# A change to a kernel

A Trainium2 kernel in Tile. Each change is traced through the code before it is run; then its result is given, and at the end why.

## The inputs

From the reference program:

~~~python
kernel_name = 'mk_adj_resnorm_d1_adj_64_67bb22'
def setup_inputs(seed: int = 0):
    np.random.seed(seed)
    _w = jnp.asarray
    def _rec_inputs():
        import jax
        import jax.numpy as jnp
        _gk = jax.random.key(seed)
        x = -0.000929 + 1 * jax.random.normal(jax.random.fold_in(_gk, 1), (8, 2048, 64), jnp.float32)
        _w = (1.0 + jnp.arange(2048, dtype=jnp.float32)) ** -0.5
        _w = _w / _w.mean()
        _pij = jnp.clip(0.00390625 * _w[:, None] * _w[None, :], 0.0, 1.0)
        _a = jax.random.uniform(jax.random.fold_in(_gk, 2), (2048, 2048)) < _pij
        adj = _a.astype(jnp.int32)
        return x, adj
    x, adj = _rec_inputs()
    def _L0_gnn_setup():
        import jax, jax.numpy as jnp
        import numpy as np
        NEG = -1e+16
        LN_EPS = 1e-05
        def _gat_layer(h, mask, b):
            scores = jnp.einsum('...nd,...md->...nm', h, h)
            scores = jnp.where(mask, scores, NEG)
            attn = jax.nn.softmax(scores, axis=-1)
            return jnp.einsum('...nm,...md->...nd', attn, h) + b
        key = jax.random.key(seed)
        ks = jax.random.split(key, 6)
        B, N, C, H, D = (8, 2048, 64, 4, 64)
        x = jax.random.normal(ks[0], (B, N, C), dtype=jnp.float32)
        graph = jax.random.randint(ks[1], (N, N), 0, 2, dtype=jnp.int32)
        bnd_h = float(np.sqrt(6.0 / (C + D)))
        Wh = jax.random.uniform(ks[2], (H, D, C), jnp.float32, -bnd_h, bnd_h)
        bh = jnp.zeros((H, D), jnp.float32)
        bnd_o = float(np.sqrt(6.0 / (H * D + D)))
        Wo = jax.random.uniform(ks[3], (D, H * D), jnp.float32, -bnd_o, bnd_o)
        bo = jnp.zeros((D,), jnp.float32)
        gamma = jnp.ones((D,), jnp.float32)
        beta = jnp.zeros((D,), jnp.float32)
        return {'x': x, 'graph': graph, 'Wh': Wh, 'bh': bh, 'Wo': Wo, 'bo': bo, 'gamma': gamma, 'beta': beta}
    _L0_gnn_all = _L0_gnn_setup()
    _L0_gnn_in = {k: v for k, v in _L0_gnn_all.items() if k in ('Wh', 'bh', 'Wo', 'bo', 'gamma', 'beta', )}
    del _L0_gnn_all
    return {
        "x": x,
        "adj": adj,
        "L0_gnn_Wh": _L0_gnn_in["Wh"],
        "L0_gnn_bh": _L0_gnn_in["bh"],
        "L0_gnn_Wo": _L0_gnn_in["Wo"],
        "L0_gnn_bo": _L0_gnn_in["bo"],
        "L0_gnn_gamma": _L0_gnn_in["gamma"],
        "L0_gnn_beta": _L0_gnn_in["beta"],
    }
~~~

## The kernel

This version passes the check below. Parts that the changes do not touch are left out, as marked.

~~~python
from contextlib import ExitStack
import math
import concourse.bass as bass
import concourse.tile as tile
from concourse import mybir
from concourse.masks import make_identity
from concourse._compat import with_exitstack
F32 = mybir.dt.float32
I32 = mybir.dt.int32
BF16 = mybir.dt.bfloat16
AF = mybir.ActivationFunctionType
OP = mybir.AluOpType
AX = mybir.AxisListType
NEG = -1e16
EPS = 1e-5
SLOPE = 0.2
FMAX = 3.4028234663852886e38
BIG = 1e16
# ... lines 19 to 21 left out
LOG_LOW = -63.0
@with_exitstack
def general_kernel(ctx: ExitStack, tc: tile.TileContext, x, adj, Wh, bh, Wo, bo, gamma, beta, out):
    nc = tc.nc
    B, N, C = x.shape
    H, D, _ = Wh.shape
    P = 128
    NB = N // P
    GI = 2
    GR = GI * P
    NG = NB // GI
    HP = H // 2
    HALF = N // 2
    const = ctx.enter_context(tc.tile_pool(name="const", bufs=1))
    big = ctx.enter_context(tc.tile_pool(name="big", bufs=1))
    epool = ctx.enter_context(tc.tile_pool(name="epool", bufs=4 * GI))
    work = ctx.enter_context(tc.tile_pool(name="work", bufs=1))
    small = ctx.enter_context(tc.tile_pool(name="small", bufs=8))
    psum = ctx.enter_context(tc.tile_pool(name="psum", bufs=2, space=bass.MemoryType.PSUM))
    def slot(dtype, name):
        return epool.tile([P, N], dtype, tag="e", name=name)
    def bank(name):
        return psum.tile([P, 512], F32, tag="t", name=name)
    turn = [0]
    def evacuate(dst, src):
        turn[0] += 1
        if turn[0] % 2:
            nc.scalar.copy(dst, src)
        else:
            nc.vector.tensor_copy(dst, src)
    ident = const.tile([P, P], F32, name="ident")
    make_identity(nc, ident)
    whT = const.tile([P, H * D], F32, name="whT")
    woT = const.tile([P, HP, D], F32, name="woT")
    bh2 = const.tile([P, HP], F32, name="bh2")
    bo2 = const.tile([P, 1], F32, name="bo2")
    gam = const.tile([P, D], F32, name="gam")
    bet = const.tile([P, D], F32, name="bet")
    mhalf = const.tile([P, 2 * GI], F32, name="mhalf")
    nc.gpsimd.memset(mhalf, -0.5)
    xT = {}
    def load_x(bp):
        st = slot(F32, f"x{bp}").rearrange("p (c b d) -> p c b d", b=2, d=C)
        for b2 in range(2):
            nc.sync.dma_start(out=st[:, :, b2, :], in_=x[2 * bp + b2].rearrange("(c p) d -> p c d", p=P))
        return st
    def transpose_x(bp, st):
        xT[bp] = big.tile([P, N], F32, tag="xT", name=f"xT{bp}", bufs=2)
        for c in range(N // 512):
            p = bank(f"px{bp}_{c}")
            for k in range(4):
                nc.tensor.transpose(p[:, k * P:(k + 1) * P],
                                    st[:, 4 * c + k].rearrange("p b d -> p (b d)"), ident)
            evacuate(xT[bp][:, c * 512:(c + 1) * 512], p)
    x0 = load_x(0)
    ws = slot(F32, "ws")
    wst = ws[:, :2 * HP * C].rearrange("p (q r c) -> p q r c", q=HP, r=2)
# ... lines 79 to 82 left out
    with nc.allow_non_contiguous_dma(reason="a few hundred bytes of parameters"):
# ... lines 84 to 86 left out
    nc.gpsimd.dma_start(out=gam, in_=gamma.partition_broadcast(P))
    nc.gpsimd.dma_start(out=bet, in_=beta.partition_broadcast(P))
    pw = bank("pw")
    for q in range(HP):
        nc.tensor.transpose(pw[:, q * P:(q + 1) * P], wst[:, q].rearrange("p r c -> p (r c)"), ident)
        nc.tensor.transpose(pw[:, 256 + q * D:256 + (q + 1) * D], wos[:, q * P:(q + 1) * P], ident[:D, :D])
    nc.vector.tensor_copy(whT, pw[:, :H * D])
    nc.vector.tensor_copy(woT.rearrange("p q d -> p (q d)"), pw[:, 256:256 + HP * D])
    hNs = [big.tile([P, NB, 3, D], F32, name=f"hN{k}") for k in range(2)]
    h2N = big.tile([P, NB, 3, D], F32, name="h2N")
    h2T = big.tile([P, N], F32, name="h2T")
    for t in hNs + [h2N]:
        nc.gpsimd.memset(t[:, :, 1, :], 1.0)
    bias = {}
    def load_mask(r):
        st = slot(I32, f"adj{r}")
        nc.sync.dma_start(out=st, in_=adj[r * P:(r + 1) * P, :])
        diag = st[:, r * P:(r + 1) * P]
        nc.vector.tensor_tensor(diag, diag, ident, OP.add)
        bias[r] = const.tile([P, N], BF16, name=f"bias{r}")
        nc.gpsimd.tensor_scalar(bias[r], st, 0.0, NEG, OP.is_le, OP.mult)
    class Unit:
        def __init__(self, n, bp, b2, hp):
            self.n, self.bp, self.b2, self.hp = n, bp, b2, hp
            self.second = hp is None
            self.E = {}
        def prepare(self):
            if self.second:
                self.hT, self.hN = h2T, h2N
                return
            if self.bp not in xT:
                transpose_x(self.bp, x0)
            n, rows = self.n, slice(self.b2 * C, (self.b2 + 1) * C)
            w = whT[rows, self.hp * P:(self.hp + 1) * P]
            xt = xT[self.bp]
            self.hT = big.tile([P, N], F32, tag="hT", name=f"hT{n}")
            for c in range(N // 512):
                p = bank(f"ph{n}_{c}")
                nc.tensor.matmul(p, w, xt[rows, c * 512:(c + 1) * 512], start=True, stop=True)
                evacuate(self.hT[:, c * 512:(c + 1) * 512], p)
            self.hN = hNs[n % 2]
            for c in range(NB // 4):
                p = bank(f"pn{n}_{c}")
                for k in range(4):
                    m = 4 * c + k
                    nc.tensor.matmul(p[:, k * P:(k + 1) * P], xt[rows, m * P:(m + 1) * P], w,
                                     start=True, stop=True)
                pv = p.rearrange("p (m j d) -> p m j d", m=4, j=2)
                for j in range(2):
                    evacuate(self.hN[:, 4 * c:4 * c + 4, 2 * j, :], pv[:, :, j, :])
        def scores(self, g, step):
            n = self.n
            i, half = divmod(step, 2)
            r = g * GI + i
            if half == 0:
                if r not in bias:
                    load_mask(r)
                for j in range(2):
                    self.E[g, i, j] = (slot(F32, f"e{n}_{g}_{i}_{j}"),
                                       small.tile([P, 2], F32, tag="mx", name=f"mx{n}_{g}_{i}_{j}"))
            ps = [psum.tile([P, HALF], F32, tag="s", name=f"s{n}_{g}_{step}_{j}") for j in range(2)]
            for c in range(HALF // 512):
                for j in range(2):
                    rows = slice(j * D, (j + 1) * D)
                    c0 = half * HALF + c * 512
                    nc.tensor.matmul(ps[j][:, c * 512:(c + 1) * 512], self.hT[rows, r * P:(r + 1) * P],
                                     self.hT[rows, c0:c0 + 512], start=True, stop=True)
            cols = slice(half * HALF, (half + 1) * HALF)
            for j in range(2):
                e, mx = self.E[g, i, j]
                nc.vector.tensor_tensor_reduce(
                    out=e[:, cols], in0=ps[j], in1=bias[r][:, cols], scale=-1.0,
                    scalar=mx[:, 0:1] if half else FMAX, op0=OP.add, op1=OP.min,
                    accum_out=mx[:, half:half + 1])
                if half:
                    nc.scalar.activation(e, e, AF.Exp, bias=mx[:, 1:2], scale=-1.0)
        def values(self, g, between):
            n = self.n
            O = [psum.tile([P, GR], F32, tag=f"o{j}", name=f"o{n}_{g}_{j}", bufs=1) for j in range(2)]
            def turned(m):
                p = bank(f"pt{n}_{g}_{m}")
                for j in range(2):
                    for i in range(GI):
                        k = (j * GI + i) * P
                        nc.tensor.transpose(p[:, k:k + P], self.E[g, i, j][0][:, m * P:(m + 1) * P], ident)
                t = work.tile([P, 512], F32, tag="et", name=f"et{n}_{g}_{m}", bufs=2)
                if m % 8 in (1, 4, 7):
                    nc.vector.tensor_copy(t, p)
                else:
                    nc.scalar.copy(t, p)
                return t
            t = None
            for m in range(NB):
# ... lines 180 to 183 left out
                ahead = turned(m + 1) if m + 1 < NB else None
                for j in range(2):
                    nc.tensor.matmul(O[j], self.hN[:, m, j:j + 2, :].rearrange("p a d -> p (a d)"),
                                     t[:, j * GR:(j + 1) * GR], start=(m == 0), stop=(m == NB - 1))
# ... lines 188 to 192 left out
            rz = work.tile([P, GR], F32, tag="rz", name=f"rz{n}_{g}")
            z = work.tile([P, GR], F32, tag="z", name=f"z{n}_{g}")
            nc.vector.reciprocal(rz[lo], O[0][hi])
            nc.vector.reciprocal(rz[hi], O[1][lo])
            nc.vector.tensor_mul(z[lo], O[0][lo], rz[lo])
            nc.vector.tensor_mul(z[hi], O[1][hi], rz[hi])
            b = bo2 if self.second else bh2[:, self.hp:self.hp + 1]
            nc.vector.tensor_scalar(z, z, b, None, OP.add)
            nc.vector.scalar_tensor_tensor(z, z, SLOPE, z, OP.mult, OP.max)
            return lambda: self.finish(g, z) if self.second else self.project(g, z)
        def project(self, g, z):
            p = bank(f"pp{self.n}_{g}")
            w = woT[:, self.hp, :]
            rows = slice(self.b2 * D, (self.b2 + 1) * D)
            nc.tensor.matmul(p[rows, :GR], w, z, start=True, stop=True)
            for i in range(GI):
                nc.tensor.matmul(p[:, GR + i * D:GR + (i + 1) * D], z[:, i * P:(i + 1) * P], w,
                                 start=True, stop=True)
            hT = h2T[rows, g * GR:(g + 1) * GR]
            hN = h2N[:, g * GI:(g + 1) * GI, 2 * self.b2, :]
            pn = p[:, GR:GR + GI * D].rearrange("p (i d) -> p i d", i=GI)
            if self.hp == 0:
                nc.vector.tensor_copy(hT, p[rows, :GR])
                nc.vector.tensor_copy(hN, pn)
            else:
                nc.vector.tensor_add(hT, hT, p[rows, :GR])
                nc.vector.tensor_add(hN, hN, pn)
        def finish(self, g, z):
            n, K = self.n, 2 * GI
            p = bank(f"pf{n}_{g}")
            for i in range(GI):
                nc.tensor.transpose(p[:, i * P:(i + 1) * P], z[:, i * P:(i + 1) * P], ident)
                r = (g * GI + i) * P
                nc.tensor.transpose(p[:, GR + i * P:GR + (i + 1) * P], xT[self.bp][:, r:r + P], ident)
            rows = p.rearrange("p (s k d) -> p s k d", s=2, d=D)
            y = work.tile([P, K, D], F32, tag="y", name=f"y{n}_{g}", bufs=2)
            def norm(src, tag):
                st = small.tile([P, 4, K], F32, tag="st", name=f"st{n}_{g}_{tag}", bufs=2)
                sq = work.tile([P, K, D], F32, tag="rz", name=f"sq{n}_{g}_{tag}")
                nc.vector.tensor_reduce(st[:, 0, :], src, AX.X, OP.add)
                nc.vector.tensor_scalar(st[:, 0, :], st[:, 0, :], 1.0 / D, None, OP.mult)
                nc.vector.tensor_tensor(y, src, st[:, 0, :].unsqueeze(2).to_broadcast([P, K, D]), OP.subtract)
                nc.vector.tensor_mul(sq, y, y)
                nc.vector.tensor_reduce(st[:, 1, :], sq, AX.X, OP.add)
                nc.vector.tensor_scalar(st[:, 2, :], st[:, 1, :], 1.0 / D, EPS, OP.mult, OP.add)
                nc.gpsimd.tensor_tensor(st[:, 3, :], st[:, 2, :], mhalf, OP.pow)
                nc.vector.tensor_mul(y, y, st[:, 3, :].unsqueeze(2).to_broadcast([P, K, D]))
            norm(rows[:, 0], 0)
            nc.vector.tensor_mul(y, y, gam.unsqueeze(1).to_broadcast([P, K, D]))
            nc.vector.tensor_add(y, y, bet.unsqueeze(1).to_broadcast([P, K, D]))
            nc.vector.tensor_add(y, y, rows[:, 1])
            norm(y, 1)
            yv = y.rearrange("p (i b) d -> p i b d", b=2)
            for b2 in range(2):
                nc.sync.dma_start(
                    out=out[2 * self.bp + b2, g * GR:(g + 1) * GR, :].rearrange("(i p) d -> p i d", p=P),
                    in_=yv[:, :, b2, :])
    units = []
    for bp in range(B // 2):
        for b2 in range(2):
            for hp in range(HP):
                units.append(Unit(len(units), bp, b2, hp))
        units.append(Unit(len(units), bp, 0, None))
    todo = [(u, g) for u in units for g in range(NG)]
    started = False
    rest = None
    xst = None
    for k, (u, g) in enumerate(todo):
        if not started:
            if rest is not None:
                rest()
                rest = None
            if g == 0:
                u.prepare()
            for s in range(2 * GI):
                u.scores(g, s)
        v, gv = todo[k + 1] if k + 1 < len(todo) else (None, 0)
        started = v is not None and not (v.second and gv == 0)
        if started and gv == 0:
            v.prepare()
        if u.second and u.bp + 1 < B // 2:
            if g == NG - 5:
                xst = load_x(u.bp + 1)
            if g == NG - 3:
                transpose_x(u.bp + 1, xst)
        def between(s):
            nonlocal rest
            if started:
                v.scores(gv, s)
            if s == 1 and rest is not None:
                rest()
                rest = None
        rest = u.values(g, between)
    rest()
@with_exitstack
def fast_kernel(ctx: ExitStack, tc: tile.TileContext, x, adj, Wh, bh, Wo, bo, gamma, beta, out, flag):
    nc = tc.nc
    B, N, C = x.shape
    H, D, _ = Wh.shape
    P = 128
    NB = N // P
    W = 512
    NC = N // W
    CB = W // P
# ... lines 297 to 307 stand in the diff
    def slot(shape, dtype, name):
        return epool.tile(shape, dtype, tag="e", name=name)
# ... lines 310 to 329 stand in the diff
    woT = const.tile([P, HP, D], F32, name="woT")
    bhb = const.tile([P, H * D], F32, name="bhb")
# ... lines 332 to 339 stand in the diff
        for h in range(2):
            st = slot([P, NB // 2, 2, C], F32, f"x{bp}_{h}")
            for b2 in range(2):
                nc.sync.dma_start(out=st[:, :, b2, :],
                                  in_=x[2 * bp + b2, h * N // 2:(h + 1) * N // 2].rearrange("(c p) d -> p c d", p=P))
            sts.append(st)
        return sts
    def transpose_x(bp, sts, h):
        if h == 0:
            xT[bp] = big.tile([P, N], F32, tag="xT", name=f"xT{bp}", bufs=1)
        p = spsum(f"px{bp}_{h}")
        for k in range(NB // 2):
            nc.tensor.transpose(p[:, k * P:(k + 1) * P], sts[h][:, k].rearrange("p b d -> p (b d)"), ident)
        nc.scalar.copy(xT[bp][:, h * 1024:(h + 1) * 1024], p)
    x0 = load_x(0)
    ws = slot([P, 1024], F32, "ws")
    wst = ws[:, :2 * HP * C].rearrange("p (q r c) -> p q r c", q=HP, r=2)
    for r in range(2):
        nc.scalar.dma_start(out=wst[:, :, r, :], in_=Wh.rearrange("(q e) d c -> (e d) q c", e=2))
    wos = ws[:D, 512:512 + H * D]
    nc.scalar.dma_start(out=wos, in_=Wo)
    nc.gpsimd.dma_start(out=bhb, in_=bh.rearrange("h d -> (h d)").partition_broadcast(P))
    for r in range(2):
        nc.gpsimd.dma_start(out=bob[:, r, :], in_=bo.partition_broadcast(P))
# ... lines 364 to 393 stand in the diff
    nc.vector.tensor_copy(whT, pw[:, :H * D])
    nc.vector.tensor_copy(woT.rearrange("p q d -> p (q d)"), pw[:, 256:256 + HP * D])
    h2T = {}
    class Unit:
# ... lines 398 to 404 stand in the diff
                if self.second:
                    self.hT = h2T[self.bp]
                    return
                if h == 0:
                    self.hT = big.tile([P, N], F32, tag="hT", name=f"hT{n}")
                rows = slice(self.b2 * C, (self.b2 + 1) * C)
                p = spsum(f"ph{n}_{h}")
                for q in range(2):
                    nc.tensor.matmul(p[:, q * W:(q + 1) * W], whT[rows, self.hp * P:(self.hp + 1) * P],
                                     xT[self.bp][rows, (2 * h + q) * W:(2 * h + q + 1) * W], start=True, stop=True)
                nc.scalar.copy(self.hT[:, h * 1024:(h + 1) * 1024], p)
                return
            if h == 0:
                self.hN = big.tile([P, NB, P], F32, tag="hN", name=f"hN{n}")
            p = spsum(f"pn{n}_{h}")
            for k in range(NB // 2):
                m = h * NB // 2 + k
                nc.tensor.transpose(p[:, k * P:(k + 1) * P], self.hT[:, m * P:(m + 1) * P], ident)
            b = bob.rearrange("p r d -> p (r d)") if self.second else bhb[:, self.hp * P:(self.hp + 1) * P]
            nc.vector.tensor_add(self.hN[:, h * NB // 2:(h + 1) * NB // 2, :], p.rearrange("p (m d) -> p m d", d=P),
                                 b.unsqueeze(1).to_broadcast([P, NB // 2, P]))
        def scores(self, c, m):
            ps = spsum(f"s{self.n}_{c}_{m}")
            for j in range(2):
                rows = slice(j * D, (j + 1) * D)
                nc.tensor.matmul(ps[:, j * W:(j + 1) * W], self.hT[rows, m * P:(m + 1) * P],
                                 self.hT[rows, c * W:(c + 1) * W], start=True, stop=True)
            e = slot([P, 2, W], F32, f"e{self.n}_{c}_{m}")
            nc.vector.tensor_tensor(e, ps.rearrange("p (j i) -> p j i", j=2),
                                    mask[c][:, m, :].unsqueeze(1).to_broadcast([P, 2, W]), OP.subtract)
            nc.scalar.activation(e, e, AF.Exp, bias=shifts[:, 1:2] if self.second else shifts[:, 0:1], scale=1.0)
# ... lines 436 to 498 stand in the diff
                rows = slice(self.b2 * D, (self.b2 + 1) * D)
                nc.tensor.matmul(p[rows, :], woT[:, self.hp, :], z, start=True, stop=True)
                dst = h2T[self.bp][rows, c * W:(c + 1) * W]
                if self.hp == 0:
                    nc.scalar.copy(dst, p[rows, :])
                else:
# ... lines 505 to 544 stand in the diff
        order += firsts[:1]
        if bp and bp < B // 2 - 1:
            order.append((bp - 1, 0, None))
        order += firsts[1:]
    order += [(B // 2 - 2, 0, None), (B // 2 - 1, 0, None)]
    units = [Unit(n, *o) for n, o in enumerate(order)]
    PER = NB // BATCH
    periods = [(u, c, q) for u in units for c in range(NC) for q in range(PER)]
    total = len(periods)
# ... lines 554 to 580 stand in the diff
        now = []
# ... lines 582 to 626 stand in the diff
    nc.sync.dma_start(out=flag, in_=fl)
def gat_kernel(tc: tile.TileContext, x, adj, Wh, bh, Wo, bo, gamma, beta, out):
    nc = tc.nc
    with tc.tile_pool(name="flags", bufs=1, space=bass.MemoryType.DRAM) as pool:
        flag = pool.tile([1, 1], I32, name="flag")
        with tc.manual_schedule():
            fast_kernel(tc, x, adj, Wh, bh, Wo, bo, gamma, beta, out, flag)
        again = nc.values_load(flag, min_val=0, max_val=1)
        with tc.If(again > 0):
            general_kernel(tc, x, adj, Wh, bh, Wo, bo, gamma, beta, out)
_INS = ["x", "adj", "L0_gnn_Wh", "L0_gnn_bh", "L0_gnn_Wo", "L0_gnn_bo", "L0_gnn_gamma", "L0_gnn_beta"]
_OUTS = [((8, 2048, 64), "float32")]
def kernel(**inputs):
    import numpy as _np
    import concourse.bacc as _bacc
    import concourse.tile as _tile
    from concourse import mybir as _mybir
    from concourse.bass_utils import run_bass_kernel_spmd as _run
    nc = _bacc.Bacc("TRN2", target_bir_lowering=False, num_devices=1)
    arrays, args = {}, []
    for name in _INS:
        a = _np.ascontiguousarray(inputs[name])
        arrays[f"in_{name}_dram"] = a
        args.append(nc.dram_tensor(f"in_{name}_dram", a.shape, _mybir.dt.from_np(a.dtype), kind="ExternalInput").ap())
    for i, (shape, dtype) in enumerate(_OUTS):
        dt = _mybir.dt.from_np(_np.dtype(dtype))
        args.append(nc.dram_tensor(f"out_{i}_dram", shape, dt, kind="ExternalOutput").ap())
    with _tile.TileContext(nc) as tc:
        gat_kernel(tc, *args)
    r = _run(nc, [arrays], core_ids=[0])
    got = tuple(r.results[0][f"out_{i}_dram"] for i in range(len(_OUTS)))
    return got[0]
~~~

## The check

Each version is built for the chip and then run in the instruction-level simulator with its race detector on. The run must end, and the outputs must be finite and agree with the reference within bounds. A version can fail by a data race, a semaphore race, a deadlock, NaN or inf, wrong values, a read of memory that it has not written, or a refusal by the build. The simulator fills memory that was never written with NaN and refuses most reads of bytes that still belong to an earlier tile. Tile gives a tile its slot at its first write; tiles of one tag take their slots in the order in which the code first writes them, while other ready work may be reordered; a deadlock over slots is found when the kernel is built.

## Change 1, to the kernel above

~~~diff
--- before.py
+++ after.py
@@ -297,11 +297,12 @@
     HP = H // 2
     BATCH = 4
     K = 2 * CB
+    DIRECT = 3
     const = ctx.enter_context(tc.tile_pool(name="const", bufs=1))
     big = ctx.enter_context(tc.tile_pool(name="big", bufs=2))
-    epool = ctx.enter_context(tc.tile_pool(name="epool", bufs=12))
+    epool = ctx.enter_context(tc.tile_pool(name="epool", bufs=13))
     accs = ctx.enter_context(tc.tile_pool(name="accs", bufs=2))
-    work = ctx.enter_context(tc.tile_pool(name="work", bufs=6))
+    work = ctx.enter_context(tc.tile_pool(name="work", bufs=7))
     small = ctx.enter_context(tc.tile_pool(name="small", bufs=4))
     psum = ctx.enter_context(tc.tile_pool(name="psum", bufs=3, space=bass.MemoryType.PSUM))
     dram = ctx.enter_context(tc.tile_pool(name="scratch", bufs=4, space=bass.MemoryType.DRAM))
@@ -310,20 +311,28 @@
     def spsum(name, dtype=F32):
         n = 2 * W * 4 // mybir.dt.size(dtype)
         return psum.tile([P, n], dtype, tag="s", name=name)
-    def tpsum(name):
-        return psum.tile([P, W], F32, tag="t", name=name, bufs=1)
+    def opsum(name):
+        return psum.tile([P, W], F32, tag="o", name=name, bufs=2)
     def wtile(name):
         return work.tile([P, W], F32, tag="w", name=name)
     ident = const.tile([P, P], F32, name="ident")
     make_identity(nc, ident)
     identb = const.tile([P, P], BF16, name="identb")
     nc.vector.tensor_copy(identb, ident)
-    ones = const.tile([P, D], F32, name="ones")
+    identi = const.tile([P, P], I32, name="identi")
+    nc.vector.tensor_copy(identi, ident)
+    centre = const.tile([P, 2, D], F32, name="centre")
+    nc.vector.tensor_scalar(centre.rearrange("p r d -> p (r d)"), ident, 1.0, None, OP.mult)
+    for r in range(2):
+        half = centre[r * D:(r + 1) * D, r, :]
+        nc.vector.tensor_scalar(half, half, -1.0 / D, None, OP.add)
+    ones = const.tile([P, 32], F32, name="ones")
     nc.gpsimd.memset(ones, 1.0)
-    shifts = const.tile([P, 3], F32, name="shifts")
+    shifts = const.tile([P, 4], F32, name="shifts")
     nc.gpsimd.memset(shifts[:, 0:1], -SHIFT1)
     nc.gpsimd.memset(shifts[:, 1:2], -SHIFT2)
     nc.gpsimd.memset(shifts[:, 2:3], BIG)
+    nc.gpsimd.memset(shifts[:, 3:4], EPS)
     mhalf = const.tile([P, K], F32, name="mhalf")
     nc.gpsimd.memset(mhalf, -0.5)
     whT = const.tile([P, H * D], F32, name="whT")
@@ -332,8 +341,9 @@
     bob = const.tile([P, 2, D], F32, name="bob")
     gam = const.tile([P, D], F32, name="gam")
     bet = const.tile([P, D], F32, name="bet")
-    stat = const.tile([P, 2, 8], F32, name="stat")
-    nc.gpsimd.memset(stat, 0.0)
+    chunks = (B // 2) * (2 * HP + 1) * NC
+    zall = const.tile([P, chunks, 8], F32, name="zall")
+    rall = const.tile([P, chunks, 8], F32, name="rall")
     xT = {}
     def load_x(bp):
         sts = []
@@ -364,30 +374,27 @@
     nc.gpsimd.dma_start(out=gam, in_=gamma.partition_broadcast(P))
     nc.gpsimd.dma_start(out=bet, in_=beta.partition_broadcast(P))
     mask = [const.tile([P, NB, W], BF16, name=f"mask{c}") for c in range(NC)]
-    def load_adj(r, h):
-        st = slot([P, N // 2], I32, f"adj{r}_{h}")
-        nc.sync.dma_start(out=st, in_=adj[r * P:(r + 1) * P, h * N // 2:(h + 1) * N // 2])
+    def load_adj(c, g):
+        st = slot([P, CB, 2 * P], I32, f"adj{c}_{g}")
+        nc.sync.dma_start(out=st, in_=adj[c * W:(c + 1) * W, g * 2 * P:(g + 1) * 2 * P].rearrange("(r p) m -> p r m", p=P))
         return st
-    def build_mask(r, h, st):
-        if r // (NB // 2) == h:
-            c0 = r * P - h * N // 2
-            nc.vector.tensor_tensor(st[:, c0:c0 + P], st[:, c0:c0 + P], ident, OP.add)
-        m = slot([P, N // 2], BF16, f"mrow{r}_{h}")
-        if h == 0:
-            nc.scalar.activation(m, st, AF.Relu, bias=shifts[:, 2:3], scale=-BIG)
-        else:
-            nc.vector.tensor_scalar(m, st, 0.0, BIG, OP.is_le, OP.mult)
-        p = spsum(f"pm{r}_{h}", BF16)
-        for k in range(NB // 2):
-            nc.tensor.transpose(p[:, k * P:(k + 1) * P], m[:, k * P:(k + 1) * P], identb)
-        c, i0 = divmod(r * P, W)
-        dst = mask[c][:, h * NB // 2:(h + 1) * NB // 2, i0:i0 + P]
-        src = p[:, :NB // 2 * P].rearrange("p (m i) -> p m i", i=P)
-        if h == 0:
-            nc.vector.tensor_copy(dst, src)
-        else:
-            nc.scalar.copy(dst, src)
-    pw = tpsum("pw")
+    def mask_rows(c, g, st):
+        if g // 2 == c:
+            for k in range(2):
+                r = 2 * (g % 2) + k
+                d = st[:, r, k * P:(k + 1) * P]
+                nc.gpsimd.tensor_tensor(d, d, identi, OP.add)
+        m = slot([P, CB, 2 * P], BF16, f"mrow{c}_{g}")
+        nc.scalar.activation(m, st, AF.Relu, bias=shifts[:, 2:3], scale=-BIG)
+        return m
+    def mask_turn(c, g, m):
+        p = spsum(f"pm{c}_{g}", BF16)
+        for k in range(2):
+            for r in range(CB):
+                i = (k * CB + r) * P
+                nc.tensor.transpose(p[:, i:i + P], m[:, r, k * P:(k + 1) * P], identb)
+        nc.vector.tensor_copy(mask[c][:, 2 * g:2 * g + 2, :], p[:, :2 * W].rearrange("p (k i) -> p k i", k=2))
+    pw = opsum("pw")
     for q in range(HP):
         nc.tensor.transpose(pw[:, q * P:(q + 1) * P], wst[:, q].rearrange("p r c -> p (r c)"), ident)
         nc.tensor.transpose(pw[:, 256 + q * D:256 + (q + 1) * D], wos[:, q * P:(q + 1) * P], ident[:D, :D])
@@ -398,7 +405,7 @@
         def __init__(self, n, bp, b2, hp):
             self.n, self.bp, self.b2, self.hp = n, bp, b2, hp
             self.second = hp is None
-            self.osb, self.rz, self.acc, self.accd, self.O = {}, {}, {}, {}, {}
+            self.terms, self.zt, self.z, self.O = {}, {}, {}, {}
         def prepare(self, part):
             n, h = self.n, part % 2
             if part < 2:
@@ -436,63 +443,60 @@
             return e
         def values(self, c, m, e):
             if m == 0:
-                self.O[c] = psum.tile([P, W], F32, tag="o", name=f"o{self.n}_{c}", bufs=1)
+                self.O[c] = opsum(f"o{self.n}_{c}")
             for j in range(2):
                 nc.tensor.matmul(self.O[c][j * D:(j + 1) * D, :], self.hN[:, m, j * D:(j + 1) * D], e[:, j, :],
                                  start=(m == 0), stop=(m == NB - 1))
-        def add_up(self, c, es):
-            first = c not in self.acc
-            if first:
-                self.acc[c] = accs.tile([P, 2, W], F32, tag="acc", name=f"acc{self.n}_{c}")
-                self.accd[c] = [es[3]]
-                nc.gpsimd.tensor_tensor(self.acc[c], es[0], es[1], OP.add)
-                nc.gpsimd.tensor_tensor(self.acc[c], self.acc[c], es[2], OP.add)
-                return
-            for e in es[:3]:
-                nc.gpsimd.tensor_tensor(self.acc[c], self.acc[c], e, OP.add)
-            if len(self.accd[c]) == 1:
-                held = self.accd[c][0]
-                t = accs.tile([P, 2, W], F32, tag="accd", name=f"accd{self.n}_{c}", bufs=1)
-                nc.vector.tensor_tensor(t, held, es[3], OP.add)
-                self.accd[c] = [t, 2]
+        def add_up(self, c, m, e):
+            if m == 0:
+                self.terms[c] = [e]
+            elif m == 1:
+                acc = accs.tile([P, 2, W], F32, tag="acc", name=f"acc{self.n}_{c}")
+                nc.gpsimd.tensor_tensor(acc, self.terms[c][0], e, OP.add)
+                self.terms[c] = [acc]
+            elif m < NB - DIRECT:
+                acc = self.terms[c][0]
+                nc.gpsimd.tensor_tensor(acc, acc, e, OP.add)
             else:
-                t = self.accd[c][0]
-                nc.vector.tensor_tensor(t, t, es[3], OP.add)
-                self.accd[c][1] += 1
-        def finish0(self, c):
-            self.osb[c] = wtile(f"osb{self.n}_{c}")
-            nc.scalar.copy(self.osb[c], self.O[c])
-            nc.vector.tensor_tensor(self.acc[c], self.acc[c], self.accd[c][0], OP.add)
-        def finish1(self, c):
+                self.terms[c].append(e)
+        def sums(self, c):
             n = self.n
-            pz = tpsum(f"pz{n}_{c}")
+            pz = spsum(f"pz{n}_{c}")
+            terms = self.terms.pop(c)
+            half = len(terms) // 2
+            for k in range(half):
+                for s in range(2):
+                    for j in range(2):
+                        q = (2 * s + j) * 32
+                        nc.tensor.matmul(pz[q:q + 32, :W], ones, terms[s * half + k][:, j, :],
+                                         start=(k == 0), stop=(k == half - 1), tile_position=(0, q))
+            zsb = wtile(f"zsb{n}_{c}")
+            nc.scalar.copy(zsb, pz[:, :W])
+            zt = small.tile([P, 2, 8], F32, tag="zt", name=f"zt{n}_{c}")
+            with nc.allow_non_contiguous_dma(reason="2 KB"):
+                for s in range(2):
+                    for j in range(2):
+                        q = (2 * s + j) * 32
+                        nc.sync.dma_start(out=zt[j * D:(j + 1) * D, s, :],
+                                          in_=zsb[q:q + 1, :].rearrange("o (p k) -> o p k", k=8))
+            o5 = wtile(f"o5{n}_{c}")
+            nc.scalar.mul(o5, self.O[c], SLOPE)
+            nc.vector.tensor_tensor(self.O[c], self.O[c], o5, OP.max)
+            self.zt[c] = zt
+        def invert(self, c):
+            n = self.n
+            k = n * NC + c
+            nc.vector.tensor_reduce(zall[:, k, :], self.zt.pop(c).rearrange("p s k -> p k s"), AX.X, OP.add)
+            nc.vector.reciprocal(rall[:, k, :], zall[:, k, :])
+            rd = dram.tile([2, W], F32, tag="rd", name=f"rd{n}_{c}")
+            nc.sync.dma_start(out=rd.rearrange("j (p k) -> (j p) k", k=8), in_=rall[:, k, :])
+            self.z[c] = wtile(f"z{n}_{c}")
             for j in range(2):
-                nc.tensor.matmul(pz[j * D:(j + 1) * D, :], ones, self.acc[c][:, j, :], start=True, stop=True)
-            zsb = wtile(f"zsb{n}_{c}")
-            nc.scalar.copy(zsb, pz)
-            self.zt = small.tile([P, 8], F32, tag="zt", name=f"zt{n}_{c}")
-            with nc.allow_non_contiguous_dma(reason="2 KB"):
-                for j in range(2):
-                    nc.sync.dma_start(out=self.zt[j * D:(j + 1) * D, :],
-                                      in_=zsb[j * D:j * D + 1, :].rearrange("o (p k) -> o p k", k=8))
-        def finish2(self, c):
-            n = self.n
-            rt = small.tile([P, 8], F32, tag="rt", name=f"rt{n}_{c}")
-            nc.vector.reciprocal(rt, self.zt)
-            nc.vector.tensor_tensor(stat[:, 0, :], stat[:, 0, :], self.zt, OP.add)
-            nc.vector.tensor_tensor(stat[:, 1, :], stat[:, 1, :], rt, OP.add)
-            rd = dram.tile([2, W], F32, tag="rd", name=f"rd{n}_{c}")
-            nc.sync.dma_start(out=rd.rearrange("j (p k) -> (j p) k", k=8), in_=rt)
-            self.rz[c] = wtile(f"rz{n}_{c}")
-            for j in range(2):
-                nc.sync.dma_start(out=self.rz[c][j * D:(j + 1) * D, :], in_=rd[j].partition_broadcast(D))
-        def finish3(self, c):
-            z = self.osb[c]
-            nc.vector.tensor_tensor(z, z, self.rz[c], OP.mult)
-            nc.vector.scalar_tensor_tensor(z, z, SLOPE, z, OP.mult, OP.max)
-        def finish4(self, c):
-            n, z = self.n, self.osb[c]
-            p = tpsum(f"pp{n}_{c}")
+                nc.sync.dma_start(out=self.z[c][j * D:(j + 1) * D, :], in_=rd[j].partition_broadcast(D))
+        def scale(self, c):
+            nc.vector.tensor_tensor(self.z[c], self.O[c], self.z[c], OP.mult)
+        def project(self, c):
+            z, p = self.z[c], self.O[c]
             if not self.second:
                 if self.bp not in h2T:
                     h2T[self.bp] = big.tile([P, N], F32, tag="h2T", name=f"h2T{self.bp}")
@@ -505,40 +509,43 @@
                     nc.vector.tensor_add(dst, dst, p[rows, :])
                 return
             for i in range(CB):
-                nc.tensor.transpose(p[:, i * P:(i + 1) * P], z[:, i * P:(i + 1) * P], ident)
-            rows = p.rearrange("p (k d) -> p k d", d=D)
-            self.y = wtile(f"y{n}_{c}")
-            self.norm(c, rows, 0)
-        def finish5(self, c):
-            if not self.second:
-                return
-            y = self.y.rearrange("p (k d) -> p k d", d=D)
-            nc.vector.tensor_mul(y, y, gam.unsqueeze(1).to_broadcast([P, K, D]))
-            nc.vector.tensor_add(y, y, bet.unsqueeze(1).to_broadcast([P, K, D]))
+                nc.tensor.matmul(p[:, i * P:(i + 1) * P], z[:, i * P:(i + 1) * P],
+                                 centre.rearrange("p r d -> p (r d)"), start=True, stop=True)
+            self.norm1(c, p.rearrange("p (k d) -> p k d", d=D))
+        def rstd(self, c, y, tag):
+            n = self.n
+            st = small.tile([P, 2, K], F32, tag="st", name=f"st{n}_{c}_{tag}")
+            sq = wtile(f"sq{n}_{c}_{tag}").rearrange("p (k d) -> p k d", d=D)
+            nc.scalar.square(sq, y)
+            nc.vector.tensor_reduce(st[:, 0, :], sq, AX.X, OP.add)
+            nc.scalar.activation(st[:, 1, :], st[:, 0, :], AF.Identity, bias=shifts[:, 3:4], scale=1.0 / D)
+            nc.gpsimd.tensor_tensor(st[:, 0, :], st[:, 1, :], mhalf, OP.pow)
+            return st[:, 0, :].unsqueeze(2).to_broadcast([P, K, D])
+        def norm1(self, c, y):
             xr = wtile(f"xr{self.n}_{c}")
             xv = xr.rearrange("p (i b d) -> p i b d", b=2, d=D)
             for b2 in range(2):
                 nc.sync.dma_start(out=xv[:, :, b2, :],
                                   in_=x[2 * self.bp + b2, c * W:(c + 1) * W, :].rearrange("(i p) d -> p i d", p=P))
-            nc.vector.tensor_add(self.y, self.y, xr)
-            self.norm(c, y, 1)
-            yv = self.y.rearrange("p (i b d) -> p i b d", b=2, d=D)
+            nc.vector.tensor_mul(y, y, self.rstd(c, y, 0))
+            nc.vector.tensor_mul(y, y, gam.unsqueeze(1).to_broadcast([P, K, D]))
+            nc.vector.tensor_add(y, y, bet.unsqueeze(1).to_broadcast([P, K, D]))
+            nc.vector.tensor_add(y, y, xr.rearrange("p (k d) -> p k d", d=D))
+            self.xr = xr
+        def norm2(self, c):
+            if not self.second:
+                return
+            y = self.O[c].rearrange("p (k d) -> p k d", d=D)
+            mu = small.tile([P, 2, K], F32, tag="mu", name=f"mu{self.n}_{c}")
+            nc.vector.tensor_reduce(mu[:, 0, :], y, AX.X, OP.add)
+            nc.scalar.mul(mu[:, 1, :], mu[:, 0, :], -1.0 / D)
+            nc.vector.tensor_add(y, y, mu[:, 1, :].unsqueeze(2).to_broadcast([P, K, D]))
+            r = self.rstd(c, y, 1)
+            nc.vector.tensor_mul(self.xr.rearrange("p (k d) -> p k d", d=D), y, r)
+            yv = self.xr.rearrange("p (i b d) -> p i b d", b=2, d=D)
             for b2 in range(2):
                 nc.sync.dma_start(out=out[2 * self.bp + b2, c * W:(c + 1) * W, :].rearrange("(i p) d -> p i d", p=P),
                                   in_=yv[:, :, b2, :])
-        def norm(self, c, src, tag):
-            n = self.n
-            y = self.y.rearrange("p (k d) -> p k d", d=D)
-            st = small.tile([P, 4, K], F32, tag="st", name=f"st{n}_{c}_{tag}")
-            sq = wtile(f"sq{n}_{c}_{tag}").rearrange("p (k d) -> p k d", d=D)
-            nc.vector.tensor_reduce(st[:, 0, :], src, AX.X, OP.add)
-            nc.vector.tensor_scalar(st[:, 0, :], st[:, 0, :], 1.0 / D, None, OP.mult)
-            nc.vector.tensor_tensor(y, src, st[:, 0, :].unsqueeze(2).to_broadcast([P, K, D]), OP.subtract)
-            nc.scalar.square(sq, y)
-            nc.vector.tensor_reduce(st[:, 1, :], sq, AX.X, OP.add)
-            nc.vector.tensor_scalar(st[:, 2, :], st[:, 1, :], 1.0 / D, EPS, OP.mult, OP.add)
-            nc.gpsimd.tensor_tensor(st[:, 3, :], st[:, 2, :], mhalf, OP.pow)
-            nc.vector.tensor_mul(y, y, st[:, 3, :].unsqueeze(2).to_broadcast([P, K, D]))
     order = []
     for bp in range(B // 2):
         firsts = [(bp, b2, hp) for b2 in range(2) for hp in range(HP)]
@@ -554,27 +561,32 @@
     jobs = {}
     def at(t, job):
         jobs.setdefault(t, []).append(job)
-    transpose_x(0, x0, 0)
-    transpose_x(0, x0, 1)
-    raw = {}
-    halves = [(r, h) for r in range(NB) for h in range(2)]
-    AHEAD = 3
-    for k in range(2 * CB):
-        raw[k] = load_adj(*halves[k])
-        if k >= AHEAD:
-            build_mask(*halves[k - AHEAD], raw.pop(k - AHEAD))
-    for part in range(4):
+    pieces = [(c, g) for c in range(NC) for g in range(NB // 2)]
+    raw, rowed = {}, {}
+    AHEAD = 4
+    def mask_job(k):
+        if k < len(pieces):
+            raw[k] = load_adj(*pieces[k])
+        if 0 <= k - AHEAD < len(pieces):
+            rowed[k - AHEAD] = mask_rows(*pieces[k - AHEAD], raw.pop(k - AHEAD))
+        if 0 <= k - AHEAD - 1 < len(pieces):
+            mask_turn(*pieces[k - AHEAD - 1], rowed.pop(k - AHEAD - 1))
+    done = 0
+    for _ in range(AHEAD):
+        mask_job(done)
+        done += 1
+    for h in range(2):
+        transpose_x(0, x0, h)
+    for part in range(2):
         units[0].prepare(part)
-    for k in range(2 * CB, len(halves) + AHEAD):
-        t = (k - 2 * CB) // 2
-        def job(k=k):
-            if k < len(halves):
-                raw[k] = load_adj(*halves[k])
-            build_mask(*halves[k - AHEAD], raw.pop(k - AHEAD))
-        if k - 2 * CB < AHEAD:
-            job()
-        else:
-            at(t - 1, job)
+    for _ in range(4):
+        mask_job(done)
+        done += 1
+    for part in range(2, 4):
+        units[0].prepare(part)
+    for t in range((len(pieces) + AHEAD + 1 - done + 1) // 2):
+        for k in (done + 2 * t, done + 2 * t + 1):
+            at(t, lambda k=k: mask_job(k))
     xst = {}
     es = []
     for t in range(total + 1):
@@ -582,45 +594,44 @@
         if t < total:
             u, c, q = periods[t]
             now = [u.scores(c, q * BATCH + k) for k in range(BATCH)]
+        for job in jobs.pop((t, "mid"), ()):
+            job()
         if t > 0:
             u, c, q = periods[t - 1]
             for k in range(BATCH):
                 u.values(c, q * BATCH + k, es[k])
-            u.add_up(c, es)
+            for k in range(BATCH):
+                u.add_up(c, q * BATCH + k, es[k])
+            if q == PER - 1:
+                at((t + 1, "mid"), lambda u=u, c=c: u.sums(c))
+                at(t + 1, lambda u=u, c=c: u.invert(c))
+                at(t + 2, lambda u=u, c=c: u.scale(c))
+                at(t + 3, lambda u=u, c=c: u.project(c))
+                at(t + 4, lambda u=u, c=c: u.norm2(c))
         es = now
         for job in jobs.pop(t, ()):
             job()
-        if t > 0:
-            if q == PER - 1:
-                last = t + 5
-                for d, f in enumerate((u.finish0, u.finish1, u.finish2, u.finish3, u.finish4, u.finish5)):
-                    if d == 0:
-                        f(c)
-                    else:
-                        at(t + d, lambda f=f, c=c: f(c))
         if t < total:
             u, c, q = periods[t]
             n = u.n + 1
             if n < len(units) and c == 2:
-                v = units[n]
-                if v.second and v.n == len(units) - 1:
-                    pass
-                at(t + 1, lambda v=v, q=q: v.prepare(q))
+                at(t + 1, lambda v=units[n], q=q: v.prepare(q))
             if c == 1 and n < len(units) and units[n].hp == 0 and units[n].b2 == 0:
                 bp = units[n].bp
                 if q == 0:
                     xst[bp] = load_x(bp)
                 elif q >= 2:
                     transpose_x(bp, xst[bp], q - 2)
-    for t in sorted(jobs):
-        for job in jobs[t]:
+    for key in sorted(jobs, key=lambda k: (k[0], 0) if isinstance(k, tuple) else (k, 1)):
+        for job in jobs[key]:
             job()
     tot = small.tile([P, 4], F32, tag="tot", name="tot", bufs=1)
-    nc.vector.tensor_reduce(tot[:, 0:2], stat, AX.X, OP.add)
+    nc.vector.tensor_reduce(tot[:, 0:1], zall.rearrange("p c k -> p (c k)"), AX.X, OP.add)
+    nc.vector.tensor_reduce(tot[:, 1:2], rall.rearrange("p c k -> p (c k)"), AX.X, OP.add)
     nc.vector.tensor_scalar(tot[:, 0:1], tot[:, 0:1], math.exp(LOG_TOP), None, OP.is_lt)
     nc.vector.tensor_scalar(tot[:, 1:2], tot[:, 1:2], math.exp(-LOG_LOW), None, OP.is_lt)
     nc.vector.tensor_mul(tot[:, 2:3], tot[:, 0:1], tot[:, 1:2])
-    pf = tpsum("pf")
+    pf = opsum("pf")
     nc.tensor.matmul(pf[0:1, 0:1], tot[:, 2:3], ones[:, 0:1], start=True, stop=True)
     fl = small.tile([1, 1], I32, tag="fl", name="fl", bufs=1)
     nc.vector.tensor_scalar(fl, pf[0:1, 0:1], P - 0.5, None, OP.is_lt)
~~~

### Trace

1. The diff, hunk by hunk.
- Pools: `DIRECT = 3`; `epool` 12 to 13 slots; `work` 6 to 7.
- PSUM: tag "t" goes and tag "o" gets two banks. New constants are `identi`, `centre`, a narrower `ones`, a fourth `shifts` column, `zall` and `rall`.
- Masks: adjacency pieces are `[P, 4, 256]` int32. `mask_rows` and `mask_turn` replace `build_mask`, and an `mrow` now lives from one job to the next.
- Sums: `add_up` keeps the last three `e` tiles of a chunk. `sums` reads them through 32-row matmuls.
- Finish: `scale`, `project`, `norm1`, `norm2` work on `self.O[c]`.
- Loop: `AHEAD = 4`, "mid" jobs after the scores, two mask jobs at the end of iterations 0 to 14.
- Tail: flag sums over `zall` and `rall`.

2. PSUM space. Tag "s" is 4096 bytes a partition, two banks, three buffers, so 6 banks. Tag "o" is 2048 bytes, two buffers, so 2 banks. The total is 8 of 8.

3. SBUF space in bytes per partition.
- Masks 4 x 16384 = 65536.
- `big`: `xT` 8192, and `hT`, `hN`, `h2T` at two buffers each, 49152; together 57344.
- `epool` 13 x 4096 = 53248; `accs` 8192; `work` 7 x 2048 = 14336.
- Constants: 512 + 256 + 512 + 512 + 128 + 16 + 32 + 1024 + 512 + 1024 + 512 + 256 + 256 = 5552. `chunks` is 4 x 5 x 4 = 80, so `zall` and `rall` take 2560 each: 10672.
- `small`: three tags of 64 bytes, four buffers, 768, plus about 20 and padding.
- Sum near 210200. The Trainium skill's SBUF page gives about 208 KiB usable, 212992. It fits.

4. Which terms does `sums` see? NB = 16. m = 0 stores `e`; m = 1 makes `acc`; m = 2 to 12 add into it; m = 13, 14, 15 append. `terms` has 4 entries and `half` is 2. Quadrants 0, 32, 64, 96 each get a two-matmul group with its own `start`. `zt` reads rows q of `zsb` for s = 0, 1, and `invert` adds the two. The values are right.

5. Operand rules. `nc.vector.tensor_tensor(self.O[c], self.O[c], o5, OP.max)` has one PSUM input and fp32 output. `scale`, `norm1` and `norm2` also have one PSUM tensor input each. The GpSimd adds and `pow` touch SBUF only. Applying the slope before dividing by a positive sum is the same function. `centre` is the identity minus 1/64 in both diagonal blocks, which subtracts the row mean of each half.

6. Tag "o" lifetimes. With the chunk's last values in iteration t, `norm2` comes at t + 4. The next chunk's O is first written at t + 1 and the one after at t + 5. Two buffers suffice.

7. Is `epool` large enough? In iteration t the order is `now = [u.scores(...)]`, then "mid" jobs, then `values` and `add_up` of period t - 1, then the jobs of t. `PER` is 4. Chunk 0 ends with period 3, handled in iteration 4, which sets `at((t + 1, "mid"), ... u.sums(c))`, that is (5, "mid"). So e13, e14, e15 stay live through the end of iteration 4 and through all scores of iteration 5.

8. Mask state beside that. After the setup `done` is 8, `raw` holds 4 to 7, `rowed` holds 3. Iteration t runs jobs 8 + 2t and 9 + 2t. Iteration 0 ends with `raw` 6 to 9 and `rowed` 5, so five slots. Iterations 1 to 4 start scores with 5 mask slots, 4 old `es` and 4 new: 13, exactly full.

9. End of iteration 4: `es` of period 4 holds 4, chunk 0 holds 3, `raw` 12 to 15 and `rowed` 11 hold 5, total 12. Job 16 loads piece 16: 13. `mask_rows(12)` then wants a fourteenth while piece 12 is its own input. `mask_turn(11)`, which would free one, is written after it. In code order no slot is free here. With slots granted late, PE could still run `mask_turn(11)`, so this place alone might survive if the slot allocator permits it.

10. Iteration 5 scores. Live on entry: 3 held, 4 of period 4, `raw` 14 to 17, `rowed` 13: 12. Score tile 0 of period 5 takes the thirteenth. Score tile 1 waits for a slot. What releases one?
- Held terms: the `sums` matmuls into `pz`, a tag "s" tile. Its order is behind s5_0 to s5_3. s5_0 is released; s5_1, s5_2, s5_3 fill the three buffers, and s5_1 cannot be read out because its `e` has no slot. `pz` therefore waits on s5_1.
- Period 4 tiles: `values` and `add_up` of iteration 5, written after `sums`. On PE, `values` stands behind the `pz` matmuls.
- Masks: `mask_rows(14)` and `mask_turn(13)` come after those, in the jobs of iteration 5.
In code order each waits on the next: score tile 1 on a slot, the slot on `values` or `sums`, `sums` on s5_1, s5_1 on score tile 1. The demand is 16 against 13.

11. Could reordering break the cycle? If `values` of period 4 moved before `sums`, its operands would be ready, since O has its second buffer and `accs` its second. But `fast_kernel` is built inside `with tc.manual_schedule():`, whose name indicates that the written order is kept. The removed code agrees: 4 + 4 `e`, one held `es[3]` and 3 raw pieces make 12, its exact pool size. How strictly it holds the order is not printed.

12. Remaining places. Later x loads come at c = 1 after the masks are done: 8 + 3 + 2 = 13, which fits. `load_adj` and the diagonal test `g // 2 == c`, r = 2(g % 2) + k, match row and column blocks. `mask_turn` writes (k, r) blocks in the layout that `mask[c]` expects. Leftover jobs are sorted mid before plain, so `sums` precedes `invert`.

13. Weighing. Arithmetic, banks, bytes and operands close. The slot count does not: three terms held for an extra period meet five mask slots, beginning at the end of iteration 4 and closing into a cycle in iteration 5. If written order is kept, this happens on every run. The forecast is a deadlock over `epool` slots found at build.

Verdict before the run: it deadlocks (chance of passing: 16 in 100).

### Result

The version deadlocked.

~~~text
DeadlockException: Deadlock detected!
Tile e0_1_5_567 (needed by I-568, InstTensorTensor from kernel.py::440) is waiting for a slot of tag 'e' of pool 'epool' (bufs=13); all of that tag's slots are held by adj1_6_465, adj1_7_481, adj2_0_530, adj2_1_544, e0_0_13_438, e0_0_14_444, e0_0_15_450, e0_1_0_500, e0_1_1_506, e0_1_2_512, e0_1_3_518, e0_1_4_561, mrow1_5_546.
Tile pz0_0_582 (needed by I-583, InstMatmult from kernel.py::471) is waiting for a slot of tag 's' of pool 'psum' (bufs=3); all of that tag's slots are held by s0_1_5_564, s0_1_6_570, s0_1_7_576.
If the tiles on a line above must be live at the same time, raise bufs= for their tag or give some of them another tag.
  line 665, in kernel: with _tile.TileContext(nc) as tc:
~~~

## Trying a fix

Step 10's cycle: held `e0_0_13` to `e0_0_15`, `e0_1_0` to `e0_1_3`, five mask tiles and `e0_1_4` fill 13 slots; `e0_1_5` waits, and `pz0_0` waits behind `s0_1_5`. The "mid" line sets `sums` behind the next scores. It must precede them; SBUF cannot hold three more slots.

~~~diff
--- before.py
+++ after.py
@@ -604,5 +604,5 @@
                 u.add_up(c, q * BATCH + k, es[k])
             if q == PER - 1:
-                at((t + 1, "mid"), lambda u=u, c=c: u.sums(c))
+                u.sums(c)
                 at(t + 1, lambda u=u, c=c: u.invert(c))
                 at(t + 2, lambda u=u, c=c: u.scale(c))
~~~

`sums` now stands after `add_up`, before the mask jobs and the next scores, so its three held tiles are released first. Scores then need 4 + 4 + 5 = 13 slots; mask jobs peak at 4 + 7 = 11. `invert` stays one iteration later, and no pool grows. The exact fit leaves no spare, but code order never exceeds it. A hidden fault in the rewritten finish is the main risk. Chance of passing: 86 in 100.

The patched version passed the check.

The pass confirms that freeing the held terms before the next scores breaks the cycle; it was not run on a chip. The patch cures the fault for the check. It gives up the deferral of `sums` past the next scores, and the "mid" loop is left idle. "It must precede them" is too strong: with `AHEAD = 1` two mask tiles would remain, and 3 + 4 + 4 + 2 = 13 fits by count; no run tested that.

## Why change 1 failed

Tiles that live together under one tag need that many slots; the message states this rule. The starting kernel met it exactly, with 12 slots for 4 + 4 `e` tiles, one held `es[3]` and 3 raw pieces. The change added one slot but held three terms for a further period beside more mask tiles.

On a chip. The build stops while the instructions are being ordered, so no program exists and nothing reaches a chip.

The trace in hindsight. The forecast was right. Step 10 decided it: its inventory and its order of waits hold. The doubt in step 9 is settled: the build got past `mask_rows(12)`, since adj1_4 is gone and mrow1_5 exists, likely because `mask_turn(11)` ran on PE meanwhile. Step 11 rested on a guess from the name `manual_schedule`. The first result agrees that `values` did not overtake `sums`, but it does not show how strictly order is kept in general. The patched version keeps `DIRECT = 3`, `AHEAD = 4` and 13 slots, so the place of `sums` was enough to decide the outcome.

To carry over. When a change makes tiles outlive their period, count every tile of that tag live at each later write to a new tile of the tag, prefetched pieces included. Then check whether the instruction that frees them needs a slot of any pool, or a turn in an engine's queue, held by work waiting for the same tag.
